# A change to a kernel

A Trainium2 kernel in raw Bass. Each change is traced through the code before it is run; then its result is given, and at the end why.

## The inputs

The reference program's inputs, by name, type and shape:

~~~text
x: float32 [3125, 256]
src: int32 [53125]
dst: int32 [53125]
edge_type_16: int32 [53125]
edge_weight: float32 [53125]
L0_gnn_thetas: float32 [3, 256, 256]
L0_gnn_phis: float32 [3, 256, 256]
L0_gnn_gammas: float32 [3, 256]
L0_gnn_betas: float32 [3, 256]
L1_gnn_basis1: float32 [8, 256, 256]
L1_gnn_att1: float32 [16, 8]
L1_gnn_root1: float32 [256, 256]
L1_gnn_bias1: float32 [256]
L1_gnn_ln1_g: float32 [256]
L1_gnn_ln1_b: float32 [256]
L1_gnn_basis2: float32 [8, 256, 256]
L1_gnn_att2: float32 [16, 8]
L1_gnn_root2: float32 [256, 256]
L1_gnn_bias2: float32 [256]
L1_gnn_ln2_g: float32 [256]
L1_gnn_ln2_b: float32 [256]
L2_gnn_W: float32 [256, 256]
L2_gnn_b: float32 [256]
L3_gnn_Wqkv: float32 [256, 768]
L3_gnn_bqkv: float32 [768]
L3_gnn_ln_attn_g: float32 [256]
L3_gnn_ln_attn_b: float32 [256]
L3_gnn_ln_res_g: float32 [256]
L3_gnn_ln_res_b: float32 [256]
L3_gnn_W_in: float32 [256, 1024]
L3_gnn_b_in: float32 [1024]
L3_gnn_W_out: float32 [1024, 256]
L3_gnn_b_out: float32 [256]
~~~

## The kernel

This version passes the check below. Parts that the changes do not touch are left out, as marked.

~~~python
import itertools
from contextlib import ExitStack, contextmanager
import numpy as np
import concourse.bass as bass
from concourse import mybir
from concourse.alu_op_type import AluOpType as ALU
FP32 = mybir.dt.float32
BF16 = mybir.dt.bfloat16
FP16 = mybir.dt.float16
I32 = mybir.dt.int32
ACT = mybir.ActivationFunctionType
AX = mybir.AxisListType
P = 128
N = 3125
D = 256
E = 53125
TILES = -(-N // P)
ROWS = TILES * P
LAST = N - (TILES - 1) * P
STEPS = -(-E // P // 8) * 8
SLOTS = P * STEPS
TAIL = E - (P - 1) * STEPS
GROUP = 8
GROUPS = STEPS // GROUP
RING = 4
LAYERS = 3
# ... lines 27 to 32 stand in the diff
EPS = 1e-5
NEG = -1e30
ROUND = 12582912.0
BLOCK_BITS = 7
NODE_BITS = 12
BITS = P // GROUP
PIECES = 4
PIECE = 12
APART = 1024.0
OTHER_MIDDLE = 2048.0
SERIAL = itertools.count()
def buffer(stack, nc, name, cols, dt=FP32):
    return stack.enter_context(nc.sbuf_tensor(f"{name}_{next(SERIAL)}", [P, cols], dt))
# ... lines 46 to 52 left out
def phase(nc, *names):
    with ExitStack() as stack:
        sems = [stack.enter_context(nc.semaphore(f"{n}_{next(SERIAL)}")) for n in names]
# ... lines 56 to 63 left out
def counted_steps(engine, sem):
    done = itertools.count(1)
    def then(instruction):
        instruction.then_inc(sem, 1)
        engine.wait_ge(sem, next(done))
    return then
def span(at, width):
    return slice(at, at + width)
def later(g):
    return not isinstance(g, int) or g >= 2
def bulk(ap, tiles=TILES):
    return ap.rearrange("p (a d) -> p a d", a=tiles)
def constants(nc, env):
    with ExitStack() as stack, phase(nc, "filled", "shaped", "grouped", "copied", "step", "turned") as \
            (filled, shaped, grouped, copied, step, turned), nc.Block() as block:
        own, bit, bits = buffer(stack, nc, "own", 1, I32), buffer(stack, nc, "bit", 1, I32), buffer(stack, nc, "bits", GROUP * BITS, BF16)
        @block.gpsimd
        def _(pool):
            pool.memset(env.ident[:], 0.0).then_inc(filled, 1)
# ... lines 83 to 108 left out
        def _(act):
            act.wait_ge(shaped, 3)
            nc.scalar.copy(env.ident16[:], env.ident[:]).then_inc(copied, 1)
# ... lines 112 to 155 left out
def edge_order(nc, env, order, target, given):
    col_a1, col_b = env.col_a1, env.col_b
    with ExitStack() as stack:
# ... lines 159 to 317 left out
        with ExitStack() as inner:
# ... lines 319 to 322 left out
            with phase(nc, *names) as (cut_high, cut, looked_up, picked, placed), \
                    nc.Block() as block:
                def part_of(g):
# ... lines 326 to 397 left out
        last, crosses = si("last", TILES), si("crosses", TILES)
# ... lines 399 to 431 left out
    body = RING * group
# ... lines 433 to 515 left out
        def sb(what, cols, dt=FP32):
# ... lines 517 to 520 left out
        self.last = sb("last", TILES, I32)
# ... lines 522 to 529 left out
    def spread_ends(self, nc, env, dram=None, nodes=()):
        order = self
# ... lines 532 to 577 left out
        self.inverse = buffer(stack, nc, f"{name}_inverse", TILES)
        self.root_inverse = buffer(stack, nc, f"{name}_root_inverse", TILES)
def shared(stack, nc):
    env = Env()
    def sb(name, cols, dt=FP32):
        return buffer(stack, nc, name, cols, dt)
    env.bank = [stack.enter_context(nc.psum_tensor(f"bank{i}", [P, 512], FP32)) for i in range(8)]
    env.ident, env.ident16, env.ones = sb("ident", P), sb("ident16", P, BF16), sb("ones", P)
    env.after, env.before = sb("after", P), sb("before", P)
    env.iota_p, env.iota_steps, env.own = sb("iota_p", P, BF16), sb("iota_steps", STEPS, FP16), sb("own", 1)
    env.iota_a1, env.inv_a1 = sb("iota_a1", TILES), sb("inv_a1", TILES)
    env.tmp = sb("tmp", STEPS)
    env.own_group, env.code, env.own_code = sb("own_group", GROUP * P, BF16), sb("code", P, BF16), sb("own_code", GROUP * P, BF16)
    env.six, env.ones16 = sb("six", 1), sb("ones16", 1, BF16)
    return env
def edge_buffers(stack, nc, env):
    env.col_a1, env.col_b = buffer(stack, nc, "col_a1", STEPS), buffer(stack, nc, "col_b", STEPS)
def edge_pass(nc, env, order, table, states, fold, tail, loads=(), prepare=None, spare=None, lent_rows=None, beside=None, mixing=None):
    with ExitStack() as stack:
        held_rows = 0 if lent_rows is None else min(RING, lent_rows[:].shape[1] // (GROUP * D))
        rows = [lent_rows[:, b * GROUP * D:(b + 1) * GROUP * D] for b in range(held_rows)] \
            + [buffer(stack, nc, "rows", GROUP * D) for _ in range(RING - held_rows)]
        lent = 0 if spare is None else min(RING, spare[:].shape[1] // (GROUP * D))
# ... lines 601 to 703 left out
def tile_at(values, a, tiles=1):
    return values[:, a * D:(a + tiles) * D]
class FinishRelational:
    def __init__(self, nc, order, own, bias, y, stats):
        self.nc, self.order, self.own, self.bias, self.y, self.stats = nc, order, own, bias, y, stats
    def prepare(self, then):
        then(self.nc.vector.tensor_tensor(out=bulk(self.own[:]), in0=bulk(self.own[:]), in1=over_tiles(self.bias[:]), op=ALU.add))
        then(self.nc.vector.tensor_tensor(out=self.own[:], in0=self.own[:], in1=self.y[:], op=ALU.add))
class FinishNormalised:
    def __init__(self, nc, order, own, bias, x, stats):
        self.nc, self.order, self.own, self.bias = nc, order, own, bias
    def prepare(self, then):
        then(self.nc.vector.tensor_tensor(out=bulk(self.own[:]), in0=bulk(self.own[:]), in1=over_row(self.order.root_inverse[:]), op=ALU.mult))
        then(self.nc.vector.tensor_tensor(out=bulk(self.own[:]), in0=bulk(self.own[:]), in1=over_tiles(self.bias[:]), op=ALU.add))
def over_tiles(row, tiles=TILES):
# ... lines 719 to 725 left out
def halves(w, cols):
    return w[:].rearrange("p (s o) -> p s o", s=2)
def by_halves(dram):
    return dram.rearrange("(s p) o -> p s o", p=P)
# ... lines 730 to 737 left out
        factor, offset = buffer(stack, nc, "factor", TILES), buffer(stack, nc, "offset", TILES)
        chunks = TILES // CHUNK
# ... lines 740 to 811 left out
    def __init__(self, big, at=0):
        self.big, self.at = big, at
    def take(self, cols, dt=FP32):
# ... lines 815 to 821 left out
        self.nc, self.env, self.order, self.big = nc, env, order, big
        lent = Lent(big[:])
        self.z, self.col_a, self.col_b = lent.take(STEPS * BITS, BF16), lent.take(STEPS), lent.take(STEPS)
        self.spot, self.lent = lent.take(STEPS), lent
        self.at = big[:, big[:].shape[1] - STEPS:]
# ... lines 827 to 836 left out
        lent = Lent(self.sort.big[:], self.sort.lent.at)
# ... lines 838 to 840 left out
        self.bits_made, self.hot, self.turned, self.copied, self.tallied, self.summed, self.totalled = sems
        nc, env, sort, order = self.sort.nc, self.sort.env, self.sort, self.sort.order
        bits_made, hot, turned, copied, tallied, summed, totalled = sems
# ... lines 844 to 846 left out
            def body(g, h):
                if later(g):
                    pe.wait_ge(copied, g - 1)
                nc.tensor.transpose(turn_bank[h][:, 0:P], sort.z[:, g * P:(g + 1) * P], env.ident16[:]).then_inc(turned, 1)
                pe.wait_ge(hot, 2 * g + 2)
                for u in range(GROUP):
                    last = nc.tensor.matmul(env.bank[2][:, 0:TILES], self.hot_b[h][:, u * P:(u + 1) * P], self.hot_a[h][:, u * TILES:(u + 1) * TILES],
                                            start=g == 0 and u == 0,
                                            stop=g == GROUPS - 1 and u == GROUP - 1)
                last.then_inc(tallied, 1)
# ... lines 857 to 863 left out
            def body(g, h):
                act.wait_ge(turned, g + 1)
                nc.scalar.copy(sort.z[:, g * P:(g + 1) * P], turn_bank[h][:, 0:P]).then_inc(copied, 1)
# ... lines 867 to 874 left out
        nc, sort, order, part = self.sort.nc, self.sort, self.sort.order, self.part
        then = counted_steps(dve, self.bits_made)
        then(nc.vector.tensor_single_scalar(part, order.node[:], BLOCK_BITS, op=ALU.logical_shift_right))
        then(nc.vector.tensor_scalar(out=sort.col_a, in0=part, scalar1=1.0, scalar2=None, op0=ALU.add))
# ... lines 879 to 885 left out
        then(nc.vector.tensor_tensor(out=order.row[:], in0=order.row[:], in1=part, op=ALU.bitwise_or))
    def group(self, dve, g, h):
        nc, env, sort = self.sort.nc, self.sort.env, self.sort
# ... lines 889 to 893 left out
        nc, env, order = self.sort.nc, self.sort.env, self.sort.order
# ... lines 895 to 911 left out
        def sb(name, cols, dt=FP32):
# ... lines 913 to 918 left out
        self.step, self.rooted, self.hot, self.used, self.opened, self.opened_row, self.masked_ends, self.summed, self.kept = sems
    def tensor(self, pe):
        nc, env = self.sort.nc, self.sort.env
# ... lines 922 to 935 left out
        nc, env, order = self.sort.nc, self.sort.env, self.sort.order
# ... lines 937 to 942 left out
        nc, env, order = self.sort.nc, self.sort.env, self.sort.order
        first, second, third, fourth = folds
        n_blk, n_stp, l_blk, l_stp, end, crosses = self.n_blk, self.n_stp, self.l_blk, self.l_stp, self.end, self.crosses
        then = counted_steps(dve, self.step)
# ... lines 947 to 951 left out
        then(nc.vector.tensor_scalar(out=order.inverse[:], in0=order.count[:], scalar1=1.0, scalar2=None, op0=ALU.add))
        then(nc.vector.reciprocal(order.inverse[:], order.inverse[:]))
        then(nc.vector.tensor_scalar(out=order.some[:], in0=order.count[:], scalar1=1.0, scalar2=None, op0=ALU.min))
# ... lines 955 to 962 left out
        then(nc.vector.tensor_tensor(out=end[:], in0=order.start[:], in1=order.count[:], op=ALU.add))
        then(nc.vector.tensor_scalar(out=end[:], in0=end[:], scalar1=-1.0, scalar2=0.0, op0=ALU.add, op1=ALU.max))
        locate(end, l_blk, l_stp)
        then(nc.vector.tensor_copy(order.last[:], end[:]))
        then(nc.vector.tensor_tensor(out=crosses[:], in0=l_blk[:], in1=n_blk[:], op=ALU.is_gt))
        then(nc.vector.tensor_tensor(out=crosses[:], in0=crosses[:], in1=order.some[:], op=ALU.mult))
        then(nc.vector.scalar_tensor_tensor(out=l_blk[:], in0=l_blk[:], scalar=1.0, in1=crosses[:], op0=ALU.add, op1=ALU.mult))
        then(nc.vector.tensor_scalar(out=order.end_block[:], in0=l_blk[:], scalar1=-1.0, scalar2=None, op0=ALU.add))
# ... lines 971 to 980 left out
        then(nc.vector.tensor_scalar(out=order.keep[:], in0=env.bank[0][:, 0:STEPS], scalar1=-1.0, scalar2=1.0, op0=ALU.mult, op1=ALU.add))
        then(nc.vector.tensor_reduce(out=self.open_all[:], in_=order.keep[:], axis=AX.X, op=ALU.min))
# ... lines 983 to 1053 left out
            def body(g, h):
                compare(g, h)
                tally(g, h)
                rank(g, h)
                look_up(g, h)
# ... lines 1059 to 1063 left out
            def body(g, h):
                for s in range(2):
                    act.wait_ge(self.code_met, 2 * g + s + 1)
                    if s == 0 and later(g):
                        act.wait_ge(self.tallied, g - 1)
                    nc.scalar.activation(self.hot_b[h][:, s * half:(s + 1) * half], self.code_bank[s][:, 0:half], ACT.Relu,
                                         bias=env.six[:, 0:1]).then_inc(self.hot_block, 1)
                for s in range(2):
                    act.wait_ge(self.crossed, 2 * g + s + 1)
                    if s == 0 and later(g):
                        act.wait_ge(self.looked_up, g - 1)
                    nc.scalar.activation(self.hot_r[h][:, s * half:(s + 1) * half], self.code_bank[s][:, 0:half], ACT.Relu,
                                         bias=env.six[:, 0:1]).then_inc(self.hot_row, 1)
                act.wait_ge(self.added, g + 1)
                if later(g):
                    act.wait_ge(self.looked_up, g - 1)
                nc.scalar.copy(bulk(self.high_low[h][:], GROUP)[:, :, 0:TILES], bulk(self.part[h][:], GROUP)).then_inc(self.cut_high, 1)
# ... lines 1081 to 1141 left out
class MoveTargets:
# ... lines 1143 to 1160 left out
            def body(g, h):
                pe.wait_ge(self.hot, g + 1)
                for u in range(GROUP):
                    pe.wait_ge(self.marked, g * GROUP + u + 1)
                    for i in range(PIECES):
                        last = nc.tensor.matmul(env.bank[i][:, 0:STEPS], self.marks[h][i][:, u * P:(u + 1) * P],
                                                self.hot_step[h][:, u * STEPS:(u + 1) * STEPS],
                                                start=g == 0 and u == 0,
                                                stop=g == GROUPS - 1 and u == GROUP - 1)
                last.then_inc(self.used, 1)
# ... lines 1171 to 1173 left out
            def body(g, h):
                act.wait_ge(self.block_made, g + 1)
                for u in range(GROUP):
                    for i in range(1, PIECES):
                        last = nc.scalar.activation(self.marks[h][i][:, u * P:(u + 1) * P], self.hot_block[h][:, u * P:(u + 1) * P], ACT.Copy,
                                                    scale=self.pieces[i][:, g * GROUP + u:g * GROUP + u + 1])
                    last.then_inc(self.marked, 1)
# ... lines 1181 to 1223 left out
    PREPARED = 4 + 2 + 6 + 3 + 2
    def behind(self, dve):
# ... lines 1226 to 1229 left out
        done = itertools.count(MoveTargets.PREPARED + 1)
# ... lines 1231 to 1246 left out
BLOCK = 4
# ... lines 1248 to 1250 left out
def block_of(turned, s, b):
    at = s * ROWS + b * BLOCK * P
# ... lines 1253 to 1258 left out
def load_relative(sp, loaded, weights, theta, phi):
    of = weights[:].rearrange("p (s o) -> p s o", s=2)
    sp.dma_start(of[:, :, 0:D], by_halves(theta)).then_inc(loaded, 16)
    sp.dma_start(of[:, :, D:], by_halves(phi)).then_inc(loaded, 16)
def first_rows(nc, env, x, turned, staged, weights, theta, phi, floor, states, table, sort):
    banks = 4
    of = weights[:].rearrange("p (s o) -> p s o", s=2)
# ... lines 1266 to 1312 left out
def relative_turn(nc, env, order, states, tail, best, turned, agg, weights, gain, shift, after, table=None, x=None, stats=None, given_x=None):
    picks = 4
    row = order.shut_row
    with ExitStack() as stack:
# ... lines 1317 to 1323 left out
        with phase(nc, *names) as sems, nc.Block() as block:
            tail_turned, cleared, scanned, back, carried, marked, picked, joined, summed, bent, counted, \
                step, variance, rooted, ready, made, filled, kept, stored, blanked, loaded = sems[:21]
# ... lines 1327 to 1338 left out
            def _(pe):
                def own_part(b):
                    if b >= 2:
                        pe.wait_ge(bent, 2 * (b - 1))
                    for s in range(2):
                        for k in range(2):
                            at = (2 * k + 1) * D + s * P
# ... lines 1346 to 1351 left out
                def add_best(a):
                    b, at = a // BLOCK, a % BLOCK
                    final = at == BLOCK - 1 or a == TILES - 1
# ... lines 1355 to 1392 left out
            def _(act):
# ... lines 1394 to 1398 left out
                nc.scalar.activation(factor[:], factor[:], ACT.Sqrt).then_inc(rooted, 1)
# ... lines 1400 to 1405 left out
            def _(dve):
# ... lines 1407 to 1424 left out
                for a in range(TILES):
# ... lines 1426 to 1428 left out
                    nc.vector.scalar_tensor_tensor(out=tile_at(best, a), in0=pick_bank(a), scalar=order.stays[:, a:a + 1],
                                                   in1=tile_at(best, a), op0=ALU.add, op1=ALU.max).then_inc(joined, 1)
# ... lines 1431 to 1440 left out
                dve.wait_ge(rooted, 1)
# ... lines 1442 to 1464 left out
            def _(sp):
# ... lines 1466 to 1472 left out
                for a in range(TILES):
                    sp.wait_ge(kept, a + 1)
                    sp.dma_start(table[a * P:(a + 1) * P, :], tile_at(best, a)).then_inc(stored, 16)
                sp.wait_ge(stored, 16 * TILES)
def relative_block(nc, env, order, target, given_x, edges, x, best, turned, agg, theta_dram, phi_dram, gains, shifts, table, states, layers=LAYERS):
    with ExitStack() as stack:
        weights = [buffer(stack, nc, "weights", 2 * 2 * D) for _ in range(2)]
# ... lines 1480 to 1484 left out
        first_rows(nc, env, x, turned, best, weights[0], theta_dram[0], phi_dram[0], floor, states, table, sort)
        for layer in range(layers):
            final = layer == layers - 1
            now, after = weights[layer % 2], None if final else weights[(layer + 1) % 2]
            loads = [(gain[:], gains[layer]), (shift[:], shifts[layer])]
            prepare = None
            if not final:
                of = after[:].rearrange("p (s o) -> p s o", s=2)
                loads += [(of[:, :, 0:D], by_halves(theta_dram[layer + 1])), (of[:, :, D:], by_halves(phi_dram[layer + 1]))]
                def prepare(then, of=of):
                    then(nc.vector.tensor_tensor(out=of[:, :, D:], in0=of[:, :, D:], in1=of[:, :, 0:D], op=ALU.subtract))
            edge_pass(nc, env, order, table, states[0:SLOTS, :], "max", tail, loads, prepare=prepare, spare=agg, lent_rows=best,
# ... lines 1497 to 1630 stand in the diff
    shares = (6, 5, 5)
    def __init__(self, nc, basis_dram, att_dram, table):
        self.nc, self.basis_dram, self.att_dram, self.table = nc, basis_dram, att_dram, table
    def room(self, stack):
        self.basis, self.att = buffer(stack, self.nc, "basis", BASES * 2 * D), buffer(stack, self.nc, "att", TYPES * BASES)
        self.weights = buffer(stack, self.nc, "mixture", 4 * D)
    def take(self, sems):
        self.basis_loaded, self.mixed, self.filed = sems
    def load(self, sp):
        sp.dma_start(self.att[:], spread(self.att_dram.rearrange("r b -> (r b)"))).then_inc(self.basis_loaded, 16)
        sp.dma_start(self.basis[:].rearrange("p (b s o) -> p b s o", b=BASES, s=2), self.basis_dram.rearrange("b (s p) o -> p b s o", p=P)
                     ).then_inc(self.basis_loaded, 16)
    def file(self, sp, c):
        sp.wait_ge(self.mixed, (c + 1) * (2 * BASES))
        sp.dma_start(self.table[:, c * (4 * D):(c + 1) * (4 * D)], self.weights[:]).then_inc(self.filed, 16)
    def group(self, dve, c, h):
# ... lines 1647 to 1649 left out
        first = c == 0
        if h == 0:
            if first:
# ... lines 1653 to 1655 left out
        for k in range(sum(self.shares[:h]), sum(self.shares[:h + 1])):
            b, r = k // 2, k % 2
            w_r = self.weights[:].rearrange("p (s o) -> p s o", s=2)[:, :, r * D:(r + 1) * D]
            basis_b = self.basis[:, b * 2 * D:(b + 1) * 2 * D].rearrange("p (s o) -> p s o", s=2)
            factor = self.att[:, c * (2 * BASES) + r * BASES + b:c * (2 * BASES) + r * BASES + b + 1]
            if b == 0:
                nc.vector.tensor_scalar(out=w_r, in0=basis_b, scalar1=factor, scalar2=None, op0=ALU.mult).then_inc(self.mixed, 1)
            else:
                dve.wait_ge(self.mixed, c * (2 * BASES) + k - 1)
                nc.vector.scalar_tensor_tensor(out=w_r, in0=basis_b, scalar=factor, in1=w_r,
                                               op0=ALU.mult, op1=ALU.add).then_inc(self.mixed, 1)
def typed_turn(nc, env, order, states, tail, out, own, y, stats, gain, shift, mixture, root_dram, table):
    pair, banks, parts = 2 * D, 5, TYPES // 2
    chunks = [(0, 1), (1, 5), (5, 10), (10, 15), (15, 20), (20, 25)]
    ahead = 5
    chunk_of = {a: c for c, (lo, hi) in enumerate(chunks) for a in range(lo, hi)}
    marks = 4
    with ExitStack() as stack:
        prefix, carry = buffer(stack, nc, "prefix", 2 * (P + 1)), buffer(stack, nc, "carry", D)
        hot = [buffer(stack, nc, "hot", P) for _ in range(marks)]
        weights, root = buffer(stack, nc, "weights", TYPES * 2 * D), buffer(stack, nc, "root", 2 * D)
        staged = [buffer(stack, nc, "staged", pair) for _ in range(parts)]
        turned_y = [buffer(stack, nc, "turned_y", D) for _ in range(2)]
# ... lines 1679 to 1683 left out
        with phase(nc, *names) as sems, nc.Block() as block:
            (loaded, lifted, cleared, scanned, back, carried, marked, picked, joined, added, rated, step, variance, rooted, ready, normed,
             shaped, bent, turned, copied, filled, read_act, read_dve, scaled, root_made, kept) = sems[:26]
            gathered, stored = sems[26:26 + len(chunks)], sems[26 + len(chunks):]
            root_bank, turn_bank, pick_bank = (env.bank[b][:, 0:D] for b in range(banks, banks + 3))
            def wait_read(engine, m):
                engine.wait_ge((read_act, read_dve)[m % 2], m // 2 + 1)
# ... lines 1691 to 1699 left out
            def _(sp):
                for c in range(parts):
                    sp.dma_start(weights[:, c * 4 * D:(c + 1) * 4 * D], mixture[:, c * 4 * D:(c + 1) * 4 * D]).then_inc(loaded, 16)
                sp.dma_start(halves(root, D), by_halves(root_dram)).then_inc(loaded, 16)
                rows_of = table.rearrange("(a p r) o -> a p (r o)", p=P, r=TYPES)
                for a in range(TILES):
                    for c in range(parts):
                        wait_read(sp, a * parts + c)
                        sp.dma_start(rows_of[a][:, c * pair:(c + 1) * pair], staged[c][:]).then_inc(stored[c], 16)
                for c in range(parts):
                    sp.wait_ge(stored[c], 16 * TILES)
            @block.tensor
            def _(pe):
                def pick(a):
                    pe.wait_ge(marked, a + 1)
                    if a >= 1:
                        pe.wait_ge(joined, a)
# ... lines 1717 to 1724 left out
                def multiply(a, c):
                    m = a * parts + c
                    if m >= banks:
                        wait_read(pe, m - banks)
# ... lines 1729 to 1761 left out
            def copy_out(engine, copy, read, m):
                engine.wait_ge(filled, m + 1)
                if m >= parts:
                    engine.wait_ge(stored[m % parts], m // parts * 16)
                copy(staged[m % parts][:], products(m)).then_inc(read, 1)
# ... lines 1767 to 1894 left out
def normal_turn(nc, env, order, states, tail, out, own, x, y, stats, gain, shift, w_dram, table):
# ... lines 1896 to 1903 left out
    with ExitStack() as stack:
        prefix, carry = buffer(stack, nc, "prefix", 2 * (P + 1)), buffer(stack, nc, "carry", D)
        hot = [buffer(stack, nc, "hot", P) for _ in range(marks)]
        weights = buffer(stack, nc, "weights", 2 * D)
# ... lines 1908 to 1912 left out
        with phase(nc, *names) as sems, nc.Block() as block:
# ... lines 1914 to 1922 left out
            def rows(tensor, c):
# ... lines 1924 to 1939 left out
            def _(pe):
# ... lines 1941 to 1969 left out
                done = 0
                for t in range(count + 2):
                    if t < count:
                        for a in itertools.islice(picks, chunks[t][1] - done):
                            pick(a)
                        done = chunks[t][1]
# ... lines 1976 to 1989 left out
            def _(act):
# ... lines 1991 to 2002 left out
                def keep_turned(a):
# ... lines 2004 to 2006 left out
                    nc.scalar.copy(turned_x[a % 2][:], turn_bank(a)).then_inc(copied, 1)
# ... lines 2008 to 2031 left out
            def _(dve):
# ... lines 2033 to 2039 left out
                def join(c):
                    lo, hi = chunks[c]
                    dve.wait_ge(gathered[c], 16 * (hi - lo))
                    for a in range(lo, hi):
                        dve.wait_ge(picked, a + 1)
                        nc.vector.scalar_tensor_tensor(out=tile_at(out, a), in0=tile_at(out, a), scalar=order.some[:, a:a + 1],
                                                       in1=pick_bank(a), op0=ALU.mult, op1=ALU.add).then_inc(joined, 1)
                        if a + marks < TILES:
                            mark(a + marks)
                    for a in range(lo, hi):
                        dve.wait_ge(joined, a + 1)
# ... lines 2051 to 2062 left out
                def factor_of(c, done):
                    lo, hi = chunks[c]
                    dve.wait_ge(rooted, done)
# ... lines 2066 to 2068 left out
                def shape(c):
                    lo, hi = chunks[c]
                    part = bulk(rows(y, c), hi - lo)
# ... lines 2072 to 2074 left out
                def add_rows(c):
                    dve.wait_ge(bent, c + 1)
                    then(nc.vector.tensor_tensor(out=rows(y, c), in0=rows(y, c), in1=rows(x, c), op=ALU.add))
# ... lines 2078 to 2089 left out
                    if t < count:
                        join(t)
                        spread_of(t, out)
                    if t >= 1:
                        shape(t - 1)
                    if t < count:
                        factor_of(t, first_norm(t))
                    if t >= 1:
                        add_rows(t - 1)
                        spread_of(t - 1, y)
                        factor_of(t - 1, second_norm(t - 1))
def relational_layers(nc, env, order, x, y, out, own, given, mixture, table, states, w_dram, next_table):
    def of(n, *which):
# ... lines 2103 to 2109 stand in the diff
        stats = buffer(stack, nc, "stats", TILES * 6)
        def loads(n):
            return [(tile[:], spread(dram)) for tile, dram in zip((bias, gain, shift), vectors(n))]
        edge_pass(nc, env, order, table, states, "weighted", tail, loads(1), prepare=FinishRelational(nc, order, own, bias, x, stats).prepare,
                  spare=out, lent_rows=y, mixing=Mixture(nc, *of(2, "basis", "att"), mixture))
        typed_turn(nc, env, order, states, tail, out, own, y, stats, gain[:], shift[:], mixture, *of(2, "root"), table)
        finish = FinishRelational(nc, order, own, bias, y, stats)
        edge_pass(nc, env, order, table, states, "weighted", tail, loads(2), prepare=finish.prepare, spare=out)
        normal_turn(nc, env, order, states, tail, out, own, x, y, stats, gain[:], shift[:], w_dram, next_table)
def normalised_layer(nc, env, order, x, out, own, bias_dram, table, states, spare, steps, given, qv_table, k_rows):
    with ExitStack() as stack:
        bias, tail = buffer(stack, nc, "bias", D), buffer(stack, nc, "tail", D)
# ... lines 2122 to 2124 left out
        wide = 3 * D
        held = buffer(stack, nc, "qkv_weights", 2 * wide), buffer(stack, nc, "qkv_bias", wide), buffer(stack, nc, "gain", 2), buffer(stack, nc, "shift", 2)
        loads = [(bias[:], spread(bias_dram)), (held[2][:], gain_dram), (held[3][:], shift_dram)]
        for at, of in ((0, 0), (1, 2), (2, 1)):
            cols = slice(of * D, (of + 1) * D)
            loads += [(halves(held[0], wide)[:, :, at * D:(at + 1) * D], by_halves(w_dram)[:, :, cols]),
                      (held[1][:, at * D:(at + 1) * D], spread(b_dram[cols]))]
        edge_pass(nc, env, order, table, states, "sum", tail, loads, prepare=finish.prepare, spare=spare, beside=steps)
        attention_turn(nc, env, order, states, tail, out, own, x, spare, stats, steps, held, qv_table, k_rows)
PAIR = 2 * D
ROW = D + 2 * HEADS
FEW = 8
GROUPS_T = STEPS // FEW
WINDOW_ROWS = ROWS + P
MANY = 3
class StepOrder:
    lead = 0
    names = ("ready", "filed", "loaded0", "loaded1", "turned", "made", "marked", "summed", "settled", "kept")
    def __init__(self, stack, nc, env, by_source, by_target, flat, window_table, k_rows):
# ... lines 2144 to 2147 left out
        self.first = env.tmp
# ... lines 2149 to 2159 left out
    def share(self, block, sems):
# ... lines 2161 to 2163 left out
        loaded, rows, whole, rest = (loaded0, loaded1), self.rows, MANY * P, STEPS - MANY * P
# ... lines 2165 to 2183 left out
        def _(pe):
            for a in range(2):
# ... lines 2186 to 2188 left out
                nc.tensor.transpose(env.bank[a][:, whole:STEPS], rows[a][0:rest, whole:whole + P], env.ident[0:rest, 0:rest]).then_inc(turned, 1)
# ... lines 2190 to 2197 left out
            nc.tensor.matmul(env.bank[5][:, 0:STEPS], shifted[:, 1:], self.first[:], start=True, stop=True).then_inc(summed, 1)
# ... lines 2199 to 2206 left out
    def ahead(self, dve):
# ... lines 2208 to 2265 left out
def attention_turn(nc, env, order, states, tail, out, own, x, y, stats, steps, held, qv_table, k_rows):
    weights, bias, gain, shift = held
    scale = float(D) ** -0.5
    wide, marks = 3 * D, 6
# ... lines 2270 to 2272 left out
    with ExitStack() as stack:
# ... lines 2274 to 2278 left out
        turned_y, staged_qv, staged_k = ([buffer(stack, nc, name, cols) for _ in range(2)] for name, cols in
# ... lines 2280 to 2283 left out
        with phase(nc, *names) as sems, nc.Block() as block:
# ... lines 2285 to 2296 left out
            def rows(tensor, c):
# ... lines 2298 to 2319 left out
            def _(pe):
# ... lines 2321 to 2363 left out
                done = 2
                for t in range(count + 2):
                    if t < count:
                        for a in itertools.islice(picks, chunks[t][1] - done):
                            pick(a)
                        done = chunks[t][1]
# ... lines 2370 to 2985 left out
                def then(instruction):
                    instruction.then_inc(step, 1)
                    dve.wait_ge(step, next(count))
# ... lines 2989 to 3129 left out
def kernel(**inputs):
# ... lines 3131 to 3136 left out
    for name in NAMES:
# ... lines 3138 to 3148 left out
        given[name] = nc.dram_tensor(f"in_{name}", a.shape, _mybir.dt.from_np(a.dtype), kind="ExternalInput").ap()
# ... lines 3150 to 3153 left out
~~~

## The check

Each version is built for the chip and then run in the instruction-level simulator with its race detector on. The run must end, and the outputs must be finite and agree with the reference within bounds. A version can fail by a data race, a semaphore race, a deadlock, NaN or inf, wrong values, a read of memory that it has not written, or a refusal by the build. The simulator fills memory that was never written with NaN and refuses most reads of bytes that still belong to an earlier tile.

## Change 1, to the kernel above

~~~diff
--- before.py
+++ after.py
@@ -27,6 +27,12 @@
 CHUNK = 5
 TYPES = 16
 BASES = 8
+PART = P // BASES
+PARTS = D // PART
+PAIRS = PARTS // 2
+FRONT = 2
+FRONTS = -(-TILES // FRONT)
+ARRANGED = 7
 HEADS = 8
 DH = D // HEADS
 DFF = 4 * D
@@ -1497,134 +1503,150 @@
                       beside=companions[layer])
             relative_turn(nc, env, order, states, tail, best, turned, agg, now, gain, shift, after, table, x, stats, given_x)
         row_norm(nc, best, x, stats=stats)
-def typed_rows(nc, env, y, turned_y, own, inverse, basis_dram, att_dram, root_dram, table):
-    pair, banks, slots = 2 * D, 5, 10
-    chunks = TYPES // 2
-    reads = TILES
+def typed_rows(nc, env, y, turned_y, own, inverse, basis_dram, att_dram, root_dram, table, spare):
+    wide = FRONT * P
     with ExitStack() as stack:
         basis, att = buffer(stack, nc, "basis", BASES * 2 * D), buffer(stack, nc, "att", TYPES * BASES)
-        weights = [buffer(stack, nc, "weights", 2 * pair) for _ in range(2)]
-        root = buffer(stack, nc, "root", 2 * D)
-        staged = [buffer(stack, nc, "staged", pair) for _ in range(slots)]
-        names = ["loaded", "root_loaded", "turned", "copied", "mixed", "filled", "read_act", "read_dve", "scaled",
-                 "rooted", "joined"] + [f"stored{s}" for s in range(slots)]
+        lent = PARTS * wide
+        root, mixer = spare[:, lent:lent + 2 * D], spare[:, lent + 2 * D:lent + 2 * D + TYPES * PART]
+        base_of, part_of, chosen = buffer(stack, nc, "base_of", BASES), buffer(stack, nc, "part_of", PART), buffer(stack, nc, "chosen", TYPES * BASES)
+        share = buffer(stack, nc, "share", TYPES)
+        fronts = [spare[:, 0:lent], buffer(stack, nc, "fronts", lent)]
+        staged = [buffer(stack, nc, "staged", TYPES * D) for _ in range(2)]
+        names = ["loaded", "root_loaded", "arranged", "turned", "copied", "fronted", "front_act", "front_dve", "filled", "read_act", "read_dve",
+                 "scaled", "rooted", "joined", "stored0", "stored1"]
         with phase(nc, *names) as sems, nc.Block() as block:
-            loaded, root_loaded, turned, copied, mixed, filled, read_act, read_dve, scaled, rooted, joined = sems[:11]
-            stored = sems[11:]
-            last_pair = chunks // 2 - 1
-            def first(i):
-                return isinstance(i, int) and i == 0
-            def over_pairs(engine, body):
-                body(0)
-                for i in range(1, last_pair):
-                    body(i)
-                body(last_pair)
-            def wait_read(engine, i, m):
-                if m >= 0:
-                    engine.wait_ge((read_act, read_dve)[m % 2], i * reads + m // 2 + 1)
+            loaded, root_loaded, arranged, turned, copied, fronted, front_act, front_dve = sems[:8]
+            filled, read_act, read_dve, scaled, rooted, joined = sems[8:14]
+            stored = sems[14:]
+            raw = staged[0]
+            def tiles_of(k):
+                return min(FRONT, TILES - k * FRONT)
+            def over_parts(front, mix):
+                for k in range(FRONTS):
+                    for q in range(PAIRS):
+                        front(k, q)
+                        if k:
+                            for j in (2 * q, 2 * q + 1):
+                                mix((k - 1) * FRONT + j // PAIRS, j % PAIRS)
+                for j in range(PAIRS * tiles_of(FRONTS - 1)):
+                    mix((FRONTS - 1) * FRONT + j // PAIRS, j % PAIRS)
             @block.sync
             def _(sp):
+                sp.dma_start(raw[:].rearrange("p (b s o) -> p b s o", b=BASES, s=2), basis_dram.rearrange("b (s p) o -> p b s o", p=P)).then_inc(loaded, 16)
                 sp.dma_start(att[:], spread(att_dram.rearrange("r b -> (r b)"))).then_inc(loaded, 16)
-                sp.dma_start(basis[:].rearrange("p (b s o) -> p b s o", b=BASES, s=2), basis_dram.rearrange("b (s p) o -> p b s o", p=P)).then_inc(loaded, 16)
-                sp.dma_start(halves(root, D), by_halves(root_dram)).then_inc(root_loaded, 16)
+                sp.dma_start(root.rearrange("p (s o) -> p s o", s=2), by_halves(root_dram)).then_inc(root_loaded, 16)
                 rows_of = table.rearrange("(a p r) o -> a p (r o)", p=P, r=TYPES)
-                def body(i):
-                    for h in range(2):
-                        for a in range(TILES):
-                            m = h * TILES + a
-                            wait_read(sp, i, m)
-                            sp.dma_start(rows_of[a][:, span((2 * i + h) * pair, pair)], staged[m % slots][:]).then_inc(stored[m % slots], 16)
-                for i in range(0, chunks // 2):
-                    body(i)
-                for s in range(slots):
-                    sp.wait_ge(stored[s], 16 * (chunks * TILES // slots))
+                for a in range(TILES):
+                    sp.wait_ge(read_act, (a + 1) * (PAIRS // 2))
+                    sp.wait_ge(read_dve, (a + 1) * (PAIRS // 2))
+                    sp.dma_start(rows_of[a], staged[a % 2][:]).then_inc(stored[a % 2], 16)
+                sp.wait_ge(stored[0], 16 * ((TILES + 1) // 2))
+                sp.wait_ge(stored[1], 16 * (TILES // 2))
                 sp.wait_ge(root_loaded, 16)
             @block.tensor
             def _(pe):
                 for a in range(TILES):
-                    if a >= banks:
-                        pe.wait_ge(copied, a - banks + 1)
+                    if a >= 5:
+                        pe.wait_ge(copied, a - 4)
                     for s in range(2):
-                        last = nc.tensor.transpose(env.bank[a % banks][:, s * P:(s + 1) * P], y[:, a * D + s * P:a * D + (s + 1) * P], env.ident[:])
+                        last = nc.tensor.transpose(env.bank[3 + a % 5][:, s * P:(s + 1) * P], y[:, a * D + s * P:a * D + (s + 1) * P], env.ident[:])
                     last.then_inc(turned, 1)
                 pe.wait_ge(copied, TILES)
+                pe.wait_ge(arranged, ARRANGED)
                 pe.wait_ge(root_loaded, 16)
-                def body(i):
-                    final = isinstance(i, int) and i == last_pair
-                    for h in range(2):
-                        pe.wait_ge(mixed, (2 * i + h + 1) * (2 * BASES))
-                        for a in range(TILES):
-                            m = h * TILES + a
-                            bank = env.bank[a % banks]
-                            if m >= banks:
-                                wait_read(pe, i, m - banks)
-                            elif not first(i):
-                                wait_read(pe, i - 1, m - banks + 2 * TILES)
-                            if final and h == 1 and a >= banks:
-                                pe.wait_ge(scaled, a - banks + 1)
-                            for s in range(2):
-                                last = nc.tensor.matmul(bank[:, 0:pair], turned_y[:, a * D + s * P:a * D + (s + 1) * P],
-                                                        weights[h][:, s * pair:(s + 1) * pair], start=s == 0, stop=s == 1)
-                            last.then_inc(filled, 1)
-                            if final and h == 1:
-                                if a >= 2:
-                                    pe.wait_ge(joined, a - 1)
-                                for s in range(2):
-                                    last = nc.tensor.matmul(env.bank[banks + a % 2][:, 0:D], turned_y[:, a * D + s * P:a * D + (s + 1) * P],
-                                                            root[:, s * D:(s + 1) * D], start=s == 0, stop=s == 1)
-                                last.then_inc(rooted, 1)
-                over_pairs(pe, body)
-            def copy_out(engine, copy, read, i, h, a):
-                m = h * TILES + a
-                engine.wait_ge(filled, i * (2 * TILES) + m + 1)
-                if m >= slots or not first(i):
-                    engine.wait_ge(stored[m % slots], (i * (2 * TILES // slots) + m // slots) * 16)
-                copy(staged[m % slots][:], env.bank[a % banks][:, 0:pair]).then_inc(read, 1)
+                def front(k, q):
+                    f, tiles = k * PAIRS + q, tiles_of(k)
+                    if f >= 3:
+                        pe.wait_ge((front_act, front_dve)[(f - 3) % 2], (f - 3) // 2 + 1)
+                    for j in range(2):
+                        for s in range(2):
+                            at = (s * PARTS + 2 * q + j) * P
+                            last = nc.tensor.matmul(
+                                env.bank[f % 3][:, j * wide:j * wide + tiles * P], basis[:, at:at + P],
+                                bulk(tile_at(turned_y, k * FRONT, tiles), tiles)[:, :, s * P:(s + 1) * P], start=s == 0, stop=s == 1)
+                    last.then_inc(fronted, 1)
+                def mix(a, q):
+                    k, m = a // FRONT, a * PAIRS + q
+                    if a % FRONT == 0:
+                        pe.wait_ge((front_act, front_dve)[q % 2], (k * PAIRS + q) // 2 + 1)
+                    if m >= 3:
+                        pe.wait_ge((read_dve, read_act)[(m - 3) % 2], (m - 3) // 2 + 1)
+                    for j in range(2):
+                        at = (2 * q + j) * wide + a % FRONT * P
+                        last = nc.tensor.matmul(env.bank[3 + m % 3][:, j * D:(j + 1) * D], fronts[k % 2][:, at:at + P], mixer, start=True, stop=True)
+                    last.then_inc(filled, 1)
+                    if q == PAIRS - 1:
+                        if a >= 2:
+                            pe.wait_ge(joined, a - 1)
+                        for s in range(2):
+                            last = nc.tensor.matmul(env.bank[6 + a % 2][:, 0:D], turned_y[:, a * D + s * P:a * D + (s + 1) * P],
+                                                    root[:, s * D:(s + 1) * D], start=s == 0, stop=s == 1)
+                        last.then_inc(rooted, 1)
+                over_parts(front, mix)
+            def keep_front(engine, copy, done, k, q):
+                f, cols = k * PAIRS + q, tiles_of(k) * P
+                engine.wait_ge(fronted, f + 1)
+                if k >= 2 and q < 2:
+                    engine.wait_ge(filled, (k - 1) * (FRONT * PAIRS))
+                copy(bulk(fronts[k % 2][:, 2 * q * wide:2 * (q + 1) * wide], 2)[:, :, 0:cols], bulk(env.bank[f % 3][:, 0:2 * wide], 2)[:, :, 0:cols]
+                     ).then_inc(done, 1)
+            def keep_rows(engine, copy, done, a, q):
+                m = a * PAIRS + q
+                engine.wait_ge(filled, m + 1)
+                if a >= 2 and q < 2:
+                    engine.wait_ge(stored[a % 2], 16 * (a // 2))
+                    engine.wait_ge(scaled, a - 1)
+                rows = staged[a % 2][:].rearrange("p (r q j o) -> p r q j o", r=TYPES, q=PAIRS, j=2)[:, :, q, :, :]
+                copy(rows, env.bank[3 + m % 3][:].rearrange("p (j r o) -> p r j o", j=2, r=TYPES)).then_inc(done, 1)
             @block.scalar
             def _(act):
                 for a in range(TILES):
                     act.wait_ge(turned, a + 1)
-                    nc.scalar.copy(tile_at(turned_y, a), env.bank[a % banks][:, 0:D]).then_inc(copied, 1)
-                def body(i):
-                    for m in range(0, 2 * TILES, 2):
-                        copy_out(act, nc.scalar.copy, read_act, i, m // TILES, m % TILES)
-                over_pairs(act, body)
+                    nc.scalar.copy(tile_at(turned_y, a), env.bank[3 + a % 5][:, 0:D]).then_inc(copied, 1)
+                act.wait_ge(arranged, ARRANGED)
+                def front(k, q):
+                    if q % 2 == 0:
+                        keep_front(act, nc.scalar.copy, front_act, k, q)
+                def mix(a, q):
+                    if q % 2:
+                        keep_rows(act, nc.scalar.copy, read_act, a, q)
+                over_parts(front, mix)
             @block.vector
             def _(dve):
-                def mix(c, h, k):
-                    b, r = k // 2, k % 2
-                    if k == 0 and (not isinstance(c, int) or c >= 2):
-                        dve.wait_ge(filled, (c - 1) * TILES)
-                    w_r = weights[h][:].rearrange("p (s o) -> p s o", s=2)[:, :, r * D:(r + 1) * D]
-                    basis_b = basis[:, b * 2 * D:(b + 1) * 2 * D].rearrange("p (s o) -> p s o", s=2)
-                    factor = att[:, span(c * (2 * BASES) + r * BASES + b, 1)]
-                    if b == 0:
-                        nc.vector.tensor_scalar(out=w_r, in0=basis_b, scalar1=factor, scalar2=None, op0=ALU.mult).then_inc(mixed, 1)
-                    else:
-                        dve.wait_ge(mixed, c * (2 * BASES) + k - 1)
-                        nc.vector.scalar_tensor_tensor(out=w_r, in0=basis_b, scalar=factor, in1=w_r,
-                                                       op0=ALU.mult, op1=ALU.add).then_inc(mixed, 1)
-                def body(i):
-                    final = isinstance(i, int) and i == last_pair
-                    for h in range(2):
-                        ahead = iter(range(0 if final and h == 1 else 2 * BASES))
-                        for a in range(TILES):
-                            if (h * TILES + a) % 2:
-                                copy_out(dve, nc.vector.tensor_copy, read_dve, i, h, a)
-                                for k in itertools.islice(ahead, 2):
-                                    mix(2 * i + h + 1, 1 - h, k)
-                            if final and h == 1:
-                                wait_read(dve, i, TILES + a)
-                                nc.vector.tensor_scalar(out=tile_at(own, a), in0=env.bank[a % banks][:, D:pair], scalar1=inverse[:, a:a + 1],
-                                                        scalar2=None, op0=ALU.mult).then_inc(scaled, 1)
-                                dve.wait_ge(rooted, a + 1)
-                                dve.wait_ge(scaled, a + 1)
-                                nc.vector.tensor_tensor(out=tile_at(own, a), in0=tile_at(own, a), in1=env.bank[banks + a % 2][:, 0:D],
-                                                        op=ALU.add).then_inc(joined, 1)
+                def own_rows(a):
+                    dve.wait_ge(read_act, (a + 1) * (PAIRS // 2))
+                    dve.wait_ge(read_dve, (a + 1) * (PAIRS // 2))
+                    nc.vector.tensor_scalar(out=tile_at(own, a), in0=staged[a % 2][:, (TYPES - 1) * D:], scalar1=inverse[:, a:a + 1],
+                                            scalar2=None, op0=ALU.mult).then_inc(scaled, 1)
+                    dve.wait_ge(rooted, a + 1)
+                    dve.wait_ge(scaled, a + 1)
+                    nc.vector.tensor_tensor(out=tile_at(own, a), in0=tile_at(own, a), in1=env.bank[6 + a % 2][:, 0:D],
+                                            op=ALU.add).then_inc(joined, 1)
+                def front(k, q):
+                    if q % 2:
+                        keep_front(dve, nc.vector.tensor_copy, front_dve, k, q)
+                def mix(a, q):
+                    if q % 2 == 0:
+                        keep_rows(dve, nc.vector.tensor_copy, read_dve, a, q)
+                    if a and q == 3:
+                        own_rows(a - 1)
+                then = counted_steps(dve, arranged)
+                then(nc.vector.tensor_reduce(out=base_of[:], in_=env.ident[:].rearrange("p (b o) -> p b o", b=BASES), axis=AX.X, op=ALU.add))
+                then(nc.vector.tensor_reduce(out=part_of[:], in_=env.ident[:].rearrange("p (b o) -> p o b", b=BASES), axis=AX.X, op=ALU.add))
                 dve.wait_ge(loaded, 32)
-                for k in range(2 * BASES):
-                    mix(0, 0, k)
-                over_pairs(dve, body)
+                by_type = chosen[:].rearrange("p (r b) -> p r b", r=TYPES)
+                then(nc.vector.tensor_tensor(out=by_type, in0=att[:].rearrange("p (r b) -> p r b", r=TYPES),
+                                             in1=base_of[:].unsqueeze(1).broadcast_to([P, TYPES, BASES]), op=ALU.mult))
+                then(nc.vector.tensor_reduce(out=share[:], in_=by_type, axis=AX.X, op=ALU.add))
+                then(nc.vector.tensor_tensor(out=mixer.rearrange("p (r o) -> p r o", r=TYPES), in0=share[:].unsqueeze(2).broadcast_to([P, TYPES, PART]),
+                                             in1=part_of[:].unsqueeze(1).broadcast_to([P, TYPES, PART]), op=ALU.mult))
+                for s in range(2):
+                    then(nc.vector.tensor_copy(
+                        basis[:, s * PARTS * P:(s + 1) * PARTS * P].rearrange("p (g b o) -> p g b o", g=PARTS, b=BASES),
+                        raw[:].rearrange("p (b s g o) -> p s g b o", b=BASES, s=2, g=PARTS)[:, s]))
+                over_parts(front, mix)
+                own_rows(TILES - 1)
 class Mixture:
     names = ("basis_loaded", "mixed", "filed")
     rounds = TYPES // 2
@@ -2103,7 +2125,7 @@
         return [given[f"L1_gnn_{w}{n}"] for w in which]
     def vectors(n):
         return [given[name] for name in (f"L1_gnn_bias{n}", f"L1_gnn_ln{n}_g", f"L1_gnn_ln{n}_b")]
-    typed_rows(nc, env, x, out, own, order.inverse, *of(1, "basis", "att", "root"), table)
+    typed_rows(nc, env, x, out, own, order.inverse, *of(1, "basis", "att", "root"), table, y)
     with ExitStack() as stack:
         tail = buffer(stack, nc, "tail", D)
         bias, gain, shift = (buffer(stack, nc, n, D) for n in ("bias", "gain", "shift"))
~~~

### Trace

1. Hunks in order.
- Constants: PART=16, PARTS=16, PAIRS=8, FRONT=2, FRONTS=13, ARRANGED=7.
- `typed_rows` is rewritten. wide=256, lent=4096. `fronts[0]`, `root` and `mixer` lie in `spare`. New buffers are `base_of`, `part_of`, `chosen`, `share`, `fronts[1]` and two `staged` of 4096 columns; `raw` is `staged[0]`. Banks: 3–7 for transposes, 0–2 for fronts, 3–5 for mixes, 6–7 for root. New semaphores are `arranged`, `fronted`, `front_act`, `front_dve`.
- The call passes `y` as `spare`; inside, `y` is x and `turned_y` is out.

2. Space. `spare` ranges are 0:4096, 4096:4608 and 4608:4864, disjoint and below TILES*D=6400. Old local columns: 4096+128+2048+512+5120=11904. New: 4096+128+8+16+128+16+4096+8192=16680, which is 66720 bytes, 19104 more. The printed `typed_turn` holds weights 4096 fewer-than-doubled? TYPES*2*D=8192, root 512, staged 8×512=4096, hot 512, turned_y 512, prefix 258, carry 256: 14338 columns, plus tail, bias, gain, shift 1024 and stats 150 from the caller, 15512 in all, plus unprinted lines. The new total is 1168 columns (4672 bytes) above that printed part. The caller's allocations are left out, so the full sum cannot be formed. Is the old content of `y` needed? Its next use is `lent_rows=y`, and the first finish reads x, so it is scratch.

3. `arranged`. The `then` calls are two reduces, a multiply, a reduce, a multiply and two copies: 7, equal to ARRANGED. Each step waits on its predecessor. `dve.wait_ge(loaded, 32)` is the full count of the two loads and precedes the reads of `att` and `raw`. PE waits for `arranged` 7 and `root_loaded` 16 before any front. Can `keep_rows` overwrite `raw` while the copies read it? ACT has `act.wait_ge(arranged, ARRANGED)`, and DVE's last `then` waits for 7.

4. Values. For p=16b+o, `base_of[p]` is one-hot in b and `part_of[p]` one-hot in o. `share[p,r]`=att[r,b(p)], and `mixer[p,(r,o)]`=att[r,b(p)]·[o=o(p)]. `basis[p,(s,g,b,o)]`=basis_b[128s+p,16g+o], from raw's (b, s, g, o) layout. Front (k,q,j) takes g=2q+j at `(s*PARTS+g)*P`. It gives out[(b,o),node]=Σ basis_b[in,16g+o]·x[node,in], landing in `fronts` at g·256+tile·128. Mix reads `at=(2q+j)*wide + a%2*P` and yields out[node,(r,o)]=Σ_b att[r,b]·front, 256 columns per j. `keep_rows` places this at r·256+q·32+j·16+o = r·256+16g+o, the `(r o)` row of the table. `own_rows` reads type 15 at `(TYPES-1)*D`, the type that the removed code took from `[D:pair]` of chunk 7.

5. PSUM groups. In a front bank j=0 runs s=0,1 and finishes before j=1's `start`. The Trainium skill, "PSUM — Partial Sum Buffer", states that a first matmul clears only the bits of the bank, not the data, so j=0's finished sum survives. Mix matmuls are single start/stop. At k=12, tiles=1: columns 0:128 and 256:384 are written, and `keep_front` copies `[:, :, 0:128]` of each half, only written bytes. Mix(24,q) reads `fronts[0]` at g·256, which was written.

6. Order of `over_parts`. At (k,q), j=2q,2q+1 gives m=16(k−1)+j, so m rises by one; the tail gives m=192..199. `filled` ends at 200 and `fronted` at 104.

7. Front banks. ACT copies even f and DVE odd f (q parity equals f parity). PE at f=3 waits `front_act`≥1 (f=0, bank 0), at f=4 `front_dve`≥1, and at f=103 `front_act`≥51 (f=100). Each names the last reader of bank f%3.

8. `fronts` reads. For even a, mix waits the copy of f=8k+q: a=0,q=1 needs `front_dve`≥1; a=24,q=7 needs `front_dve`≥52, which is f=103. Odd a follows the even tile's eight waits on PE. Overwrite: `keep_front` at k=2, q=0 (ACT) and q=1 (DVE) waits `filled`≥16, all mixes of `fronts[0]`. Those were issued during k=1, before front(2,0). Later q sit behind that wait on the same engine.

9. Mix banks. DVE reads even m, ACT odd m. At m=3 PE waits `read_dve`≥1 (m=0, bank 3), at m=4 `read_act`≥1, at m=199 `read_dve`≥99 (m=196). For m<3, `pe.wait_ge(copied, TILES)` covers the transpose copies. Transpose a waits `copied`≥a−4, the copy of a−5 in the same bank.

10. `staged`. SP waits for both read counts ≥4(a+1), which covers all eight copies of tile a. Can two DMAs share `stored[a%2]` in flight? The store of a needs a's copies, which waited `stored`≥16·(a//2), the full count of a−2. The final counts are 16·13 and 16·12 for 13 even and 12 odd tiles. `own_rows(a−2)` reads `staged[a%2]`; `engine.wait_ge(scaled, a - 1)` covers it at q=0 (DVE) and q=1 (ACT). `own_rows(a−2)` is issued at mix(a−1,3), earlier in DVE order. The first store from `staged[0]` follows the `raw` load through `loaded`, `arranged` and the read counts.

11. Root banks. The write for tile a waits `joined`≥a−1, the add of a−2 in the same bank. The add waits `rooted`≥a+1 and `scaled`≥a+1. While DVE reads bank 6+(a−1)%2, PE's root write for a goes to the other bank. Banks 6 and 7 from the transposes are covered by `copied`≥25.

12. Deadlock? All three engines walk one sequence. PE's waits name earlier positions: f−3, m−3, the fronts of the previous k, and `joined` from mix(a−1,3). The ACT and DVE waits on `fronted` and `filled` name PE work at the same position or earlier, and those on `stored`, `scaled` and the read counts name earlier work. `own_rows(a−1)` at mix(a,3) needs `rooted`≥a, from mix(a−1,7). The final `own_rows(24)` needs read counts of 100, and each engine makes 100 copies. No cycle forms.

13. Operands. All are fp32, in SBUF or PSUM, starting at partition 0; no DVE instruction has two PSUM inputs. The moving operand is [128,2,128] with step 256 inside the row, 256 columns, into a flat 256-column output. The Trainium skill does not say whether the builder accepts those differing shapes. The `basis` copies and `keep_rows` use three free dims, inside the 4-D layout that the skill's "SBUF — State Buffer" page describes, and their steps stay below 32768. The end-of-phase code is left out.

14. Weighing. No race, deadlock, unwritten read or wrong index follows from the printed lines. Two risks of refusal remain open: SBUF growth of 19104 bytes, and the 3-D moving operand. The riskiest new access is the overwrite of `staged[a%2]` while the store and `own_rows` read it, closed by the `stored[a % 2]` and `scaled, a - 1` waits. The forecast is a pass.

Verdict before the run: it passes the check (chance of passing: 70 in 100).

### Result

The version passed the check.

## Why change 1 passed

A near version failed with a data race:

~~~text
PsumBankConflict: PSUM bank conflict (core 0): PE WRITE(bank7) and the earlier DVE READ(bank7) both use PSUM bank 7, partitions 0-31, and nothing orders them: the earlier instruction is DVE instruction #4254 and engine PE is only synchronized with DVE instructions through #4252.
Prior Instruction I-27623 : DVE TensorTensor wait:S[scaled_401]>=1 out=[dt.float32@own_133_set:[[6400, 128], [1, 256]]] in=[dt.float32@own_133_set:[[6400, 128], [1, 256]], dt.float32@bank7_set:[[512, 128], [1, 256]]] op=AluOpType.add  update:S[joined_403]++1
[cut]
~~~

From that version to this one (the hunks that bear on the fault; one other is left out):

~~~diff
--- before.py
+++ after.py
@@ -1571,9 +1571,9 @@
                     if a % FRONT == 0:
                         pe.wait_ge((front_act, front_dve)[q % 2], (k * PAIRS + q) // 2 + 1)
-                    if m >= 4:
-                        pe.wait_ge((read_dve, read_act)[m % 2], (m - 4) // 2 + 1)
+                    if m >= 3:
+                        pe.wait_ge((read_dve, read_act)[(m - 3) % 2], (m - 3) // 2 + 1)
                     for j in range(2):
                         at = (2 * q + j) * wide + a % FRONT * P
-                        last = nc.tensor.matmul(env.bank[3 + m % 4][:, j * D:(j + 1) * D], fronts[k % 2][:, at:at + P], mixer, start=True, stop=True)
+                        last = nc.tensor.matmul(env.bank[3 + m % 3][:, j * D:(j + 1) * D], fronts[k % 2][:, at:at + P], mixer, start=True, stop=True)
                     last.then_inc(filled, 1)
                     if q == PAIRS - 1:
@@ -1581,5 +1581,5 @@
                             pe.wait_ge(joined, a - 1)
                         for s in range(2):
-                            last = nc.tensor.matmul(env.bank[7][:, a % 2 * D:(a % 2 + 1) * D], turned_y[:, a * D + s * P:a * D + (s + 1) * P],
+                            last = nc.tensor.matmul(env.bank[6 + a % 2][:, 0:D], turned_y[:, a * D + s * P:a * D + (s + 1) * P],
                                                     root[:, s * D:(s + 1) * D], start=s == 0, stop=s == 1)
                         last.then_inc(rooted, 1)
@@ -1622,5 +1622,5 @@
                     dve.wait_ge(rooted, a + 1)
                     dve.wait_ge(scaled, a + 1)
-                    nc.vector.tensor_tensor(out=tile_at(own, a), in0=tile_at(own, a), in1=env.bank[7][:, a % 2 * D:(a % 2 + 1) * D],
+                    nc.vector.tensor_tensor(out=tile_at(own, a), in0=tile_at(own, a), in1=env.bank[6 + a % 2][:, 0:D],
                                             op=ALU.add).then_inc(joined, 1)
                 def front(k, q):
~~~

The deciding rule comes from the Trainium skill, "PSUM — Partial Sum Buffer": two engines on one bank and quadrant collide even at disjoint columns. The message applies the same rule.

The near version kept both root products in `env.bank[7][:, a % 2 * D:(a % 2 + 1) * D]`. `pe.wait_ge(joined, a - 1)` names only the add of tile a−2, enough for the columns but not for the bank. The message's read waits on `scaled` ≥ 1, so it is tile 0's add in `own_rows(0)`, issued at m=11. The write is likely tile 1's root matmul at m=15. With the wait on m−4, PE's latest DVE wait was at m=14, for the copy of m=10. That copy stands two DVE instructions before the add, which fits #4252 against #4254.

Here `env.bank[6 + a % 2][:, 0:D]` puts neighbouring tiles in different banks, so the last reader of a root bank is the add of a−2, exactly what the `joined` wait names. The ring `3 + m % 3` frees bank 6. It also makes m=8a+7 wait for the DVE copy of m=8a+4, issued after `own_rows(a - 1)`; whether that alone would satisfy the checker is not run.

On a chip. No chip run of this version is shown, and a pass in the simulator leaves that open.

The trace in hindsight. Step 11 decided it: "PE's root write for a goes to the other bank", with the `joined` wait covering the same-bank add of a−2. Step 14 ranked the `staged` overwrite as riskiest, while the near version broke at the root banks. The result settles both open doubts of refusal: the 19104 extra bytes fit, and the builder accepts the [128,2,128] moving operand into a flat 256-column output. Step 2's total and its treatment of `y` as scratch rested partly on left-out lines, as did the end of the phase in step 13.

To carry over. When a matmul result is double-buffered in PSUM and another engine reads it, check that the two slots lie in different banks, or that the writer's wait names the last read of the whole bank and not only of its own columns.
